# First version of a hand-synchronised token-embedding, distance-attention and soft-tree FFN kernel, pipelined in four groups across five engines

A Trainium2 kernel in raw Bass, reviewed for correctness before it was run.

## The reference

~~~python
import numpy as np
import jax
import jax.numpy as jnp
def _softmax(x, axis=-1):
    return jax.nn.softmax(x, axis=axis)
def _gelu(x):
    return jax.nn.gelu(x, approximate=True)
def _silu(x):
    return jax.nn.silu(x)
def _sigmoid(x):
    return jax.nn.sigmoid(x)
def _layernorm(x, axis=-1, eps=1e-05):
    m = jnp.mean(x, axis=axis, keepdims=True)
    v = jnp.var(x, axis=axis, keepdims=True)
    return (x - m) / jnp.sqrt(v + eps)
def _scatter_add(tgt, idx, src, axis=0):
    return tgt.at[idx].add(src)
def _segment_sum(src, seg, n):
    return jax.ops.segment_sum(src, seg, n)
kernel_name = 'mk_lm_tower_d1_tok_ids512_r4_4409b7'
def setup_inputs(seed: int=0):
    np.random.seed(seed)
    _w = jnp.asarray
    def _rec_inputs():
        import jax
        import jax.numpy as jnp
        _rk = jax.random.key(seed)
        x = jax.random.randint(jax.random.fold_in(_rk, 1), (16, 128), 0, 12564, jnp.int32)
        return x
    x = _rec_inputs()
    def _L0_tok_setup():
        import jax, jax.numpy as jnp
        import numpy as np
        VOCAB = 50257
        EMBED = 128
        key = jax.random.key(seed)
        k1, k2 = jax.random.split(key)
        x = jax.random.randint(k1, (8, 512), 0, VOCAB, dtype=jnp.int64 if jax.config.jax_enable_x64 else jnp.int32)
        w = jax.random.normal(k2, (VOCAB, EMBED), dtype=jnp.float32)
        return {'x': x, 'w': w}
    _L0_tok_all = _L0_tok_setup()
    _L0_tok_in = {k: v for k, v in _L0_tok_all.items() if k in ('w',)}
    del _L0_tok_all
    def _L0_attn_setup():
        import jax, jax.numpy as jnp
        import numpy as np
        B, N, IN_F, OUT_F, HEAD_D = (4, 1024, 128, 128, 64)
        THRESHOLD_LAMBDA_MIN = 0.001
        key = jax.random.key(seed)
        kx, kq, kk, kv = jax.random.split(key, 4)
        x = jax.random.normal(kx, (B, N, IN_F), dtype=jnp.float32)
        s = 1.0 / np.sqrt(IN_F)
        Wq = jax.random.uniform(kq, (HEAD_D, IN_F), dtype=jnp.float32, minval=-s, maxval=s)
        Wk = jax.random.uniform(kk, (HEAD_D, IN_F), dtype=jnp.float32, minval=-s, maxval=s)
        Wv = jax.random.uniform(kv, (OUT_F, IN_F), dtype=jnp.float32, minval=-s, maxval=s)
        log_lambda = jnp.zeros((1,), dtype=jnp.float32)
        return {'x': x, 'Wq': Wq, 'Wk': Wk, 'Wv': Wv, 'log_lambda': log_lambda}
    _L0_attn_all = _L0_attn_setup()
    _L0_attn_in = {k: v for k, v in _L0_attn_all.items() if k in ('Wq', 'Wk', 'Wv', 'log_lambda')}
    del _L0_attn_all
    def _L0_ffn_setup():
        import jax, jax.numpy as jnp
        import numpy as np
        DIM, DEPTH, MULT = (128, 3, 4)
        E = 2 ** DEPTH
        HID = MULT * DIM
        B, S = (4, 256)
        def _leaf_probs(flat_x, rw, rb):
            n_tok = flat_x.shape[0]
            leaf = jnp.ones((n_tok, 1), dtype=flat_x.dtype)
            for d in range(DEPTH):
                off, n = (2 ** d - 1, 2 ** d)
                logits = flat_x @ rw[off:off + n].T + rb[off:off + n]
                p = jax.nn.sigmoid(logits)
                leaf = (leaf[:, :, None] * jnp.stack([1.0 - p, p], axis=2)).reshape(n_tok, 2 * n)
            return leaf
        key = jax.random.key(seed)
        ks = jax.random.split(key, 7)
        sd = 1.0 / np.sqrt(DIM)
        sh = 1.0 / np.sqrt(HID)
        return {'x': jax.random.normal(ks[0], (B, S, DIM), dtype=jnp.float32), 'rw': jax.random.normal(ks[1], (E - 1, DIM), dtype=jnp.float32) * sd, 'rb': jax.random.normal(ks[2], (E - 1,), dtype=jnp.float32) * sd, 'w1': jax.random.normal(ks[3], (E, DIM, HID), dtype=jnp.float32) * sd, 'b1': jax.random.normal(ks[4], (E, HID), dtype=jnp.float32) * sd, 'w2': jax.random.normal(ks[5], (E, HID, DIM), dtype=jnp.float32) * sh, 'b2': jax.random.normal(ks[6], (E, DIM), dtype=jnp.float32) * sh}
    _L0_ffn_all = _L0_ffn_setup()
    _L0_ffn_in = {k: v for k, v in _L0_ffn_all.items() if k in ('rw', 'rb', 'w1', 'b1', 'w2', 'b2')}
    del _L0_ffn_all
    return {'x': x, 'L0_tok_w': _L0_tok_in['w'], 'L0_attn_Wq': _L0_attn_in['Wq'], 'L0_attn_Wk': _L0_attn_in['Wk'], 'L0_attn_Wv': _L0_attn_in['Wv'], 'L0_attn_log_lambda': _L0_attn_in['log_lambda'], 'L0_ffn_rw': _L0_ffn_in['rw'], 'L0_ffn_rb': _L0_ffn_in['rb'], 'L0_ffn_w1': _L0_ffn_in['w1'], 'L0_ffn_b1': _L0_ffn_in['b1'], 'L0_ffn_w2': _L0_ffn_in['w2'], 'L0_ffn_b2': _L0_ffn_in['b2']}
def reference(x, L0_tok_w, L0_attn_Wq, L0_attn_Wk, L0_attn_Wv, L0_attn_log_lambda, L0_ffn_rw, L0_ffn_rb, L0_ffn_w1, L0_ffn_b1, L0_ffn_w2, L0_ffn_b2):
    import jax
    import jax.numpy as jnp
    def _L0_tok_ref(x, w):
        import jax, jax.numpy as jnp
        import numpy as np
        VOCAB = 50257
        EMBED = 128
        return jnp.take(w, x, axis=0)
    def _L0_attn_ref(x, Wq, Wk, Wv, log_lambda):
        import jax, jax.numpy as jnp
        import numpy as np
        B, N, IN_F, OUT_F, HEAD_D = (4, 1024, 128, 128, 64)
        THRESHOLD_LAMBDA_MIN = 0.001
        Q = jnp.einsum('bni,di->bnd', x, Wq)
        K = jnp.einsum('bni,di->bnd', x, Wk)
        V = jnp.einsum('bni,oi->bno', x, Wv)
        q_sq = jnp.sum(Q * Q, axis=-1)
        k_sq = jnp.sum(K * K, axis=-1)
        cross = jnp.einsum('bnd,bmd->bnm', Q, K)
        dist_sq = jnp.maximum(q_sq[:, :, None] + k_sq[:, None, :] - 2.0 * cross, 0.0)
        lam = jnp.clip(jnp.exp(log_lambda[0]), THRESHOLD_LAMBDA_MIN, None)
        logits = -dist_sq / (2.0 * lam * lam)
        attn = jax.nn.softmax(logits, axis=-1)
        out = jnp.einsum('bnm,bmo->bno', attn, V)
        return out
    def _L0_ffn_ref(x, rw, rb, w1, b1, w2, b2):
        import jax, jax.numpy as jnp
        import numpy as np
        DIM, DEPTH, MULT = (128, 3, 4)
        E = 2 ** DEPTH
        HID = MULT * DIM
        B, S = (4, 256)
        def _leaf_probs(flat_x, rw, rb):
            n_tok = flat_x.shape[0]
            leaf = jnp.ones((n_tok, 1), dtype=flat_x.dtype)
            for d in range(DEPTH):
                off, n = (2 ** d - 1, 2 ** d)
                logits = flat_x @ rw[off:off + n].T + rb[off:off + n]
                p = jax.nn.sigmoid(logits)
                leaf = (leaf[:, :, None] * jnp.stack([1.0 - p, p], axis=2)).reshape(n_tok, 2 * n)
            return leaf
        b, s, dim = x.shape
        flat_x = x.reshape(b * s, dim)
        leaf_probs = _leaf_probs(flat_x, rw, rb)
        h = jnp.einsum('nd,edh->neh', flat_x, w1) + b1[None]
        h = jax.nn.gelu(h, approximate=False)
        y = jnp.einsum('neh,ehd->ned', h, w2) + b2[None]
        out = jnp.einsum('ned,ne->nd', y, leaf_probs)
        return out.reshape(b, s, dim)
    h = _L0_tok_ref(x, L0_tok_w)
    h = h + _L0_attn_ref(_layernorm(h, axis=-1), L0_attn_Wq, L0_attn_Wk, L0_attn_Wv, L0_attn_log_lambda)
    h = h + _L0_ffn_ref(_layernorm(h, axis=-1), L0_ffn_rw, L0_ffn_rb, L0_ffn_w1, L0_ffn_b1, L0_ffn_w2, L0_ffn_b2)
    return h
_drawn_inputs = setup_inputs
def setup_inputs(seed=0):
    import zlib
    import numpy as np
    out = dict(_drawn_inputs(seed))
    spreads = {}
    factors = {'L0_ffn_rb': 4.41, 'L0_ffn_b2': 3.03}
    for name, (base, spread) in spreads.items():
        noise = np.random.default_rng([zlib.crc32(name.encode()), seed]).standard_normal(out[name].shape)
        drawn = base * np.exp(spread * noise) if base else spread * noise
        out[name] = jnp.asarray(drawn.astype(out[name].dtype))
    for name, factor in factors.items():
        out[name] = (out[name] * factor).astype(out[name].dtype)
    return out
~~~

## The kernel

A first version; none has passed the check yet.

The kernel gathers token embeddings, applies layer norm and RBF-distance attention per sequence, then evaluates all eight experts of a depth-3 soft decision tree, with residuals added on chip. It handles sequences in four groups of four and overlaps the attention of group n with the expert matmuls of group n-1 in sixteen slots. Expert matmuls use float32r operands split into high and low parts, three products per tile, to keep near-fp32 accuracy. ScalarE and VectorE alternate in making the high half of each gelu tile so that neither engine limits the pipeline.

~~~python
import concourse.bass as bass
from concourse import mybir
from contextlib import ExitStack
def kernel_body(
    nc: bass.Bass,
    x: bass.AP,
    tok_w: bass.AP,
    wq: bass.AP,
    wk: bass.AP,
    wv: bass.AP,
    log_lambda: bass.AP,
    rw: bass.AP,
    rb: bass.AP,
    w1: bass.AP,
    b1: bass.AP,
    w2: bass.AP,
    b2: bass.AP,
    out: bass.AP,
):
    f32 = mybir.dt.float32
    f32r = mybir.dt.float32r
    i32 = mybir.dt.int32
    ALU = mybir.AluOpType
    ACT = mybir.ActivationFunctionType
    AX = mybir.AxisListType
    P = 128
    NB, S = x.shape
    D = tok_w.shape[1]
    HD = wq.shape[0]
    E, _, HID = w1.shape
    NODES = rw.shape[0]
    GB = 4
    G = NB // GB
    N = GB * S
    KT = HID // P
    UT = 2
    UPE = KT // UT
    U = E * UPE
    HS = 4
    AUG = HD + 2
    LN_EPS = 1e-5
    LAM_MIN = 0.001
    ROWS = NODES + E + E * KT
    assert S == P and D == P and N * 4 == 2048 and UPE == 2
    b1_rows = b1.rearrange("e (k p) -> (e k) p", p=P)
    w2_d = w2.rearrange("e (k p) d -> e p k d", p=P)
    out_d = out.rearrange("b p d -> p b d")
    leaf_d = nc.dram_tensor("leaf_scratch", (G, E, N), f32, kind="Internal").ap()
    ctx = ExitStack()
    with ctx:
        def sb(name, shape, dt=f32):
            return ctx.enter_context(nc.sbuf_tensor(name, shape, dt))
        def sem(name):
            return ctx.enter_context(nc.semaphore(name))
        ident = sb("ident", [P, P])
        ids_rows = sb("ids_rows", [32, S], i32)
        ids_cols = sb("ids_cols", [P, 32], i32)
        h = sb("h", [P, NB, D])
        wqk_rows = sb("wqk_rows", [P, D])
        wv_rows = sb("wv_rows", [P, D])
        small_rows = sb("small_rows", [P, D])
        wqkv_t = sb("wqkv_t", [P, 2 * HD + D])
        small_t = sb("small_t", [P, ROWS])
        rb_bc = sb("rb_bc", [P, NODES])
        lam = sb("lam", [P, 6])
        neg_half = sb("neg_half", [P, GB])
        w1_raw = sb("w1_raw", [P, E, HID])
        w2_raw = sb("w2_raw", [P, E, KT, D])
        w1_hi = sb("w1_hi", [P, E, HID], f32r)
        w1_lo = sb("w1_lo", [P, E, HID], f32r)
        w2_hi = sb("w2_hi", [P, E, KT, D], f32r)
        w2_lo = sb("w2_lo", [P, E, KT, D], f32r)
        stats = sb("stats", [P, GB, 6])
        meanvar = sb("meanvar", [P, GB, 2])
        veps = sb("veps", [P, GB])
        rstd = sb("rstd", [P, GB])
        xn = sb("xn", [P, GB, D])
        xn_t = sb("xn_t", [P, N])
        qk = sb("qk", [P, GB, 2, AUG])
        v = sb("v", [P, GB, D])
        sq = sb("sq", [P, GB, 2, HD])
        q_t = sb("q_t", [AUG, N])
        k_t = sb("k_t", [AUG, N])
        dist = sb("dist", [P, GB, S])
        dmin = sb("dmin", [P, GB])
        ebias = sb("ebias", [P, GB])
        prob = sb("prob", [P, GB, S])
        rowsum = sb("rowsum", [P, GB])
        rinv = sb("rinv", [P, GB])
        prob_t = sb("prob_t", [P, N])
        x_t = sb("x_t", [P, N])
        x_hi = sb("x_hi", [P, N], f32r)
        x_lo = sb("x_lo", [P, N], f32r)
        z = sb("z", [P, GB, NODES])
        th = sb("th", [P, GB, NODES])
        side = sb("side", [P, GB, NODES, 2])
        leaf2 = sb("leaf2", [P, GB, 2, 2])
        leaf3 = sb("leaf3", [P, GB, 4, 2])
        leaf_t = sb("leaf_t", [E, N])
        leaf_bc = sb("leaf_bc", [P, E, N])
        g_full = sb("g_full", [P, 2, UT * N])
        g_hi = sb("g_hi", [P, HS, UT * N], f32r)
        g_lo = sb("g_lo", [P, HS, UT * N], f32r)
        acc = sb("acc", [P, N])
        part = sb("part", [P, 2, N])
        out_sb = sb("out_sb", [P, GB, D])
        hid = [ctx.enter_context(nc.psum_tensor(f"hid{i}", [P, UT * N], f32)) for i in range(2)]
        y = [ctx.enter_context(nc.psum_tensor(f"y{i}", [P, N], f32)) for i in range(2)]
        pa = [ctx.enter_context(nc.psum_tensor(f"pa{i}", [P, N], f32)) for i in range(2)]
        ids_cleared = sem("ids_cleared")
        ids_in = sem("ids_in")
        ids_turned = sem("ids_turned")
        rows_in = sem("rows_in")
        consts_in = sem("consts_in")
        weights_in = [sem(f"weights_in{e}") for e in range(E)]
        gathered_first = sem("gathered_first")
        gathered_rest = sem("gathered_rest")
        ident_zero = sem("ident_zero")
        ident_ready = sem("ident_ready")
        consts_set = sem("consts_set")
        rows_turned = sem("rows_turned")
        proj_ready = sem("proj_ready")
        small_ready = sem("small_ready")
        lam_exp = sem("lam_exp")
        lam_step = sem("lam_step")
        w_hi_done = sem("w_hi_done")
        w_lo_done = sem("w_lo_done")
        ln_stats = sem("ln_stats")
        ln_var = sem("ln_var")
        ln_veps = sem("ln_veps")
        ln_rstd = sem("ln_rstd")
        ln_done = sem("ln_done")
        xn_turned = sem("xn_turned")
        xn_t_ready = sem("xn_t_ready")
        qkv_done = sem("qkv_done")
        qk_ready = sem("qk_ready")
        v_ready = sem("v_ready")
        sq_done = sem("sq_done")
        norms_done = sem("norms_done")
        qk_turned = sem("qk_turned")
        q_t_ready = sem("q_t_ready")
        k_t_ready = sem("k_t_ready")
        cross_done = sem("cross_done")
        dist_ready = sem("dist_ready")
        dmin_ready = sem("dmin_ready")
        ebias_ready = sem("ebias_ready")
        prob_ready = sem("prob_ready")
        rinv_ready = sem("rinv_ready")
        prob_turned = sem("prob_turned")
        prob_t_ready = sem("prob_t_ready")
        pv_done = sem("pv_done")
        h_ready = sem("h_ready")
        x_turned = sem("x_turned")
        x_t_ready = sem("x_t_ready")
        x_hi_ready = sem("x_hi_ready")
        x_lo_ready = sem("x_lo_ready")
        router_done = sem("router_done")
        z_ready = sem("z_ready")
        th_ready = sem("th_ready")
        side_ready = sem("side_ready")
        leaf2_ready = sem("leaf2_ready")
        leaf3_ready = sem("leaf3_ready")
        leaf_turned = sem("leaf_turned")
        leaf_t_ready = sem("leaf_t_ready")
        leaf_stored = sem("leaf_stored")
        leaf_first = sem("leaf_first")
        leaf_second = sem("leaf_second")
        up_done = sem("up_done")
        gelu_done = sem("gelu_done")
        g_hi_done = sem("g_hi_done")
        g_lo_done = sem("g_lo_done")
        down_done = sem("down_done")
        mixed = sem("mixed")
        added = sem("added")
        acc_turned = sem("acc_turned")
        out_ready = sem("out_ready")
        out_stored = sem("out_stored")
        rw_t = small_t[:, 0:NODES]
        def b2_t(e):
            return small_t[:, NODES + e:NODES + e + 1]
        def b1_t(e, k):
            c = NODES + E + e * KT + k
            return small_t[:, c:c + 1]
        neg_s = lam[:, 4:5]
        pos_s = lam[:, 5:6]
        def rows(g):
            return h[:, bass.ds(g * GB, GB), :]
        def hi_on_act(u):
            return u % 2 == 0
        block = ctx.enter_context(nc.Block())
        @block.sync
        def _(sp):
            sp.wait_ge(ids_cleared, 1)
            sp.dma_start(ids_rows[0:NB, :], x).then_inc(ids_in, 16)
            sp.dma_start(wqk_rows[0:HD, :], wq).then_inc(rows_in, 16)
            sp.dma_start(wqk_rows[HD:2 * HD, :], wk).then_inc(rows_in, 16)
            sp.dma_start(wv_rows[:, :], wv).then_inc(rows_in, 16)
            sp.dma_start(small_rows[0:NODES, :], rw).then_inc(rows_in, 16)
            sp.dma_start(small_rows[NODES:NODES + E, :], b2).then_inc(rows_in, 16)
            sp.dma_start(small_rows[NODES + E:ROWS, :], b1_rows).then_inc(rows_in, 16)
            for e in range(E):
                sp.dma_start(w1_raw[:, e, :], w1[e, :, :]).then_inc(weights_in[e], 16)
                sp.dma_start(w2_raw[:, e, :, :], w2_d[e, :, :, :]).then_inc(weights_in[e], 16)
            def spread_leaves(n, first):
                sp.wait_ge(leaf_t_ready, n + 1)
                sp.dma_start(leaf_d[bass.ds(n, 1), :, :].rearrange("a e t -> (a e) t"),
                             leaf_t[:, :]).then_inc(leaf_stored, 16)
                sp.wait_ge(leaf_stored, 16 * n + 16)
                for part_of, (done, e0) in enumerate(((leaf_first, 0), (leaf_second, E // 2))):
                    if not first:
                        sp.wait_ge(mixed, (n - 1) * E + e0 + E // 2)
                    src = leaf_d[bass.ds(n, 1), e0:e0 + E // 2, :].rearrange("a e t -> a (e t)")
                    sp.dma_start(leaf_bc[:, e0:e0 + E // 2, :].rearrange("p e t -> p (e t)"),
                                 src.to_broadcast([P, (E // 2) * N])).then_inc(done, 16)
            def store(g):
                sp.wait_ge(out_ready, g + 1)
                sp.dma_start(out_d[:, bass.ds(g * GB, GB), :], out_sb[:, :, :]).then_inc(out_stored, 16)
            spread_leaves(0, True)
            with sp.Fori(0, G - 1) as g:
                spread_leaves(g + 1, False)
                store(g)
            store(G - 1)
            sp.wait_ge(out_stored, 16 * G)
        @block.gpsimd
        def _(pool):
            nc.gpsimd.memset(ident[:, :], 0.0).then_inc(ident_zero, 1)
            nc.gpsimd.memset(neg_half[:, :], -0.5).then_inc(consts_set, 1)
            pool.wait_ge(ident_zero, 1)
            nc.gpsimd.affine_select(out=ident[:, :], in_=ident[:, :], compare_op=ALU.not_equal, fill=1.0,
                                    base=0, pattern=[[-1, P]], channel_multiplier=1).then_inc(ident_ready, 1)
            def gather(b, done):
                nc.gpsimd.indirect_dma_start(
                    out=h[:, b, :], out_offset=None, in_=tok_w,
                    in_offset=bass.IndirectOffsetOnAxis(ap=ids_cols[:, b:b + 1], axis=0)).then_inc(done, 16)
            def inverse_deviation(n, k):
                pool.wait_ge(consts_set, 1)
                pool.wait_ge(ln_var, 2 * n + k + 1)
                nc.gpsimd.tensor_scalar(veps[:, :], meanvar[:, :, 1], LN_EPS, None, ALU.add).then_inc(ln_veps, 1)
                pool.wait_ge(ln_veps, 2 * n + k + 1)
                nc.gpsimd.tensor_tensor(rstd[:, :], veps[:, :], neg_half[:, :], ALU.pow).then_inc(ln_rstd, 1)
            def weights_low(e):
                pool.wait_ge(w_hi_done, e + 1)
                nc.gpsimd.tensor_tensor(w1_lo[:, e, :], w1_raw[:, e, :], w1_hi[:, e, :].bitcast(f32), ALU.subtract)
                nc.gpsimd.tensor_tensor(w2_lo[:, e, :, :], w2_raw[:, e, :, :], w2_hi[:, e, :, :].bitcast(f32),
                                        ALU.subtract).then_inc(w_lo_done, 1)
            def add(g, e):
                pool.wait_ge(mixed, g * E + e + 1)
                if e > 1:
                    pool.wait_ge(added, g * (E - 1) + e - 1)
                nc.gpsimd.tensor_tensor(acc[:, :], acc[:, :], part[:, e % 2, :], ALU.add).then_inc(added, 1)
            pool.wait_ge(ids_turned, 1)
            pool.wait_ge(consts_set, 1)
            for b in range(GB):
                gather(b, gathered_first)
            inverse_deviation(0, 0)
            for e in range(3):
                weights_low(e)
            for b in range(GB, 2 * GB):
                gather(b, gathered_rest)
            inverse_deviation(0, 1)
            for e in range(3, E):
                weights_low(e)
                if e < 5:
                    for b in range(GB * (e - 1), GB * e):
                        gather(b, gathered_rest)
            def slots(g, n, ss, attention):
                for s in ss:
                    if s % 2 == 0 and s > 2:
                        add(g, s // 2 - 1)
                    if attention and s == 2:
                        inverse_deviation(n, 0)
                    if attention and s == 10:
                        inverse_deviation(n, 1)
            with pool.Fori(0, G - 1) as g:
                slots(g, g + 1, range(2, U), True)
                add(g, E - 1)
            slots(G - 1, G, range(2, U), False)
            add(G - 1, E - 1)
        @block.scalar
        def _(act):
            act.dma_start(rb_bc[:, :], rb.rearrange("(a n) -> a n", a=1).to_broadcast([P, NODES])).then_inc(consts_in, 16)
            act.dma_start(lam[:, 0:1], log_lambda.rearrange("(a n) -> a n", a=1).to_broadcast([P, 1])).then_inc(consts_in, 16)
            act.wait_ge(consts_in, 32)
            nc.scalar.activation(lam[:, 1:2], lam[:, 0:1], ACT.Exp).then_inc(lam_exp, 1)
            def turned(n):
                act.wait_ge(xn_turned, n + 1)
                nc.scalar.activation(xn_t[:, :], pa[0][:, :], ACT.Copy).then_inc(xn_t_ready, 1)
            def values(n):
                act.wait_ge(qkv_done, n + 1)
                for i in range(2):
                    src = pa[i][:, :].rearrange("p (b c) -> p b c", b=2)[:, :, 2 * HD:]
                    last = nc.scalar.activation(v[:, 2 * i:2 * i + 2, :], src, ACT.Copy)
                last.then_inc(v_ready, 1)
            def queries(n):
                act.wait_ge(qk_turned, n + 1)
                nc.scalar.activation(q_t[:, :], pa[0][0:AUG, :], ACT.Copy).then_inc(q_t_ready, 1)
            def softmax(n):
                act.wait_ge(ebias_ready, n + 1)
                for b in range(GB):
                    last = nc.scalar.activation(prob[:, b, :], dist[:, b, :], ACT.Exp, bias=ebias[:, b:b + 1],
                                                scale=neg_s, accum_out=rowsum[:, b:b + 1])
                last.then_inc(prob_ready, 1)
            def probs_turned(n):
                act.wait_ge(prob_turned, n + 1)
                nc.scalar.activation(prob_t[:, :], pa[1][:, :], ACT.Copy).then_inc(prob_t_ready, 1)
            def expert_input(n):
                act.wait_ge(x_turned, n + 1)
                nc.scalar.activation(x_t[:, :], pa[1][:, :], ACT.Copy).then_inc(x_t_ready, 1)
            def input_high(n, first):
                act.wait_ge(x_t_ready, n + 1)
                if not first:
                    act.wait_ge(up_done, n * U * UT)
                nc.scalar.activation(x_hi[:, :], x_t[:, :], ACT.Copy).then_inc(x_hi_ready, 1)
            def router_tanh(n):
                act.wait_ge(z_ready, n + 1)
                nc.scalar.activation(th[:, :, :], z[:, :, :], ACT.Tanh, scale=0.5).then_inc(th_ready, 1)
            def leaves_turned(n):
                act.wait_ge(leaf_turned, n + 1)
                nc.scalar.activation(leaf_t[:, :], pa[0][0:E, :], ACT.Copy).then_inc(leaf_t_ready, 1)
            def gelu(g, u, first=False):
                e, kp = u // UPE, u % UPE
                for t in range(UT):
                    act.wait_ge(up_done, (g * U + u) * UT + t + 1)
                    if t == 0 and (not first or u >= 2):
                        act.wait_ge(g_lo_done, g * U + u - 1)
                    last = nc.scalar.activation(g_full[:, u % 2, t * N:(t + 1) * N],
                                                hid[u % 2][:, t * N:(t + 1) * N], ACT.Gelu,
                                                bias=b1_t(e, kp * UT + t))
                last.then_inc(gelu_done, 1)
                if hi_on_act(u):
                    act.wait_ge(gelu_done, g * U + u + 1)
                    if not first or u >= HS:
                        act.wait_ge(down_done, g * U + u - HS + 1)
                    nc.scalar.activation(g_hi[:, u % HS, :], g_full[:, u % 2, :], ACT.Copy).then_inc(g_hi_done, 1)
            turned(0)
            values(0)
            queries(0)
            act.wait_ge(lam_step, 3)
            softmax(0)
            probs_turned(0)
            for e in range(E):
                act.wait_ge(weights_in[e], 32)
                nc.scalar.activation(w1_hi[:, e, :], w1_raw[:, e, :], ACT.Copy)
                nc.scalar.activation(w2_hi[:, e, :, :], w2_raw[:, e, :, :], ACT.Copy).then_inc(w_hi_done, 1)
                if e == 2:
                    expert_input(0)
                    input_high(0, True)
            router_tanh(0)
            leaves_turned(0)
            gelu(0, 0, True)
            gelu(0, 1, True)
            def slots(g, n, ss, attention, first):
                for s in ss:
                    if attention and s == 13:
                        expert_input(n)
                        input_high(n, False)
                    if s + 2 < U:
                        gelu(g, s + 2, first)
                    elif attention:
                        gelu(n, s + 2 - U)
                    if attention:
                        if s == 3:
                            turned(n)
                        if s == 4:
                            values(n)
                        if s == 6:
                            queries(n)
                        if s == 8:
                            softmax(n)
                        if s == 9:
                            probs_turned(n)
                        if s == 14:
                            router_tanh(n)
                        if s == 15:
                            leaves_turned(n)
            slots(0, 1, range(0, 2), False, True)
            with act.Fori(0, G - 1) as g:
                slots(g, g + 1, range(2, U), True, False)
                slots(g + 1, g + 2, range(0, 2), False, False)
            slots(G - 1, G, range(2, U), False, False)
        @block.vector
        def _(dve):
            dve.memset(ids_rows[:, :], 0).then_inc(ids_cleared, 1)
            dve.memset(qk[:, :, 0, HD + 1:HD + 2], 1.0)
            dve.memset(qk[:, :, 1, HD:HD + 1], 1.0)
            dve.wait_ge(ids_in, 16)
            for j in range(S // 32):
                last = dve.transpose(ids_cols[32 * j:32 * j + 32, :], ids_rows[:, 32 * j:32 * j + 32])
            last.then_inc(ids_turned, 1)
            def layer_norm(n, k):
                for b in range(GB):
                    last = dve.bn_stats(stats[:, b, :], h[:, bass.ds(n * GB + b, 1), :].rearrange("p a d -> p (a d)"))
                last.then_inc(ln_stats, 1)
                dve.wait_ge(gathered_first, 16 * GB)
                dve.wait_ge(ln_stats, 2 * n + k + 1)
                for b in range(GB):
                    last = dve.bn_aggr(meanvar[:, b, :], stats[:, b, :])
                last.then_inc(ln_var, 1)
            def normalize(n, k):
                dve.wait_ge(ln_rstd, 2 * n + k + 1)
                for b in range(GB):
                    last = dve.tensor_scalar(xn[:, b, :], h[:, bass.ds(n * GB + b, 1), :].rearrange("p a d -> p (a d)"),
                                             meanvar[:, b, 0:1], rstd[:, b:b + 1], ALU.subtract, ALU.mult)
                last.then_inc(ln_done, 1)
            def queries_keys(n):
                dve.wait_ge(qkv_done, n + 1)
                for i in range(2):
                    src = pa[i][:, :].rearrange("p (b c) -> p b c", b=2)[:, :, 0:2 * HD].rearrange("p b (j c) -> p b j c", j=2)
                    last = dve.tensor_copy(qk[:, 2 * i:2 * i + 2, :, 0:HD], src)
                last.then_inc(qk_ready, 1)
                dve.wait_ge(qk_ready, n + 1)
                for j, scale in ((0, 1.0), (1, 0.25)):
                    last = dve.scalar_tensor_tensor(out=sq[:, :, j, :], in0=qk[:, :, j, 0:HD], scalar=scale,
                                                    in1=qk[:, :, j, 0:HD], op0=ALU.mult, op1=ALU.mult)
                last.then_inc(sq_done, 1)
                dve.wait_ge(sq_done, n + 1)
                for j in range(2):
                    last = dve.tensor_reduce(qk[:, :, j, HD + j:HD + j + 1], sq[:, :, j, :], AX.X, ALU.add)
                last.then_inc(norms_done, 1)
            def keys(n):
                dve.wait_ge(qk_turned, n + 1)
                dve.tensor_copy(k_t[:, :], pa[1][0:AUG, :]).then_inc(k_t_ready, 1)
            def distances(n):
                dve.wait_ge(cross_done, n + 1)
                dve.tensor_scalar(dist[:, :, :].rearrange("p b m -> p (b m)"), pa[0][:, :], 0.0, None,
                                  ALU.max).then_inc(dist_ready, 1)
                dve.wait_ge(dist_ready, n + 1)
                dve.tensor_reduce(dmin[:, :], dist[:, :, :], AX.X, ALU.min).then_inc(dmin_ready, 1)
                dve.wait_ge(dmin_ready, n + 1)
                dve.tensor_scalar(ebias[:, :], dmin[:, :], pos_s, None, ALU.mult).then_inc(ebias_ready, 1)
            def attend(n):
                dve.wait_ge(prob_ready, n + 1)
                dve.reciprocal(rinv[:, :], rowsum[:, :]).then_inc(rinv_ready, 1)
                dve.wait_ge(rinv_ready, n + 1)
                dve.wait_ge(pv_done, n + 1)
                for b in range(GB):
                    hb = h[:, bass.ds(n * GB + b, 1), :].rearrange("p a d -> p (a d)")
                    last = dve.scalar_tensor_tensor(out=hb, in0=pa[0][:, b * D:(b + 1) * D], scalar=rinv[:, b:b + 1],
                                                    in1=hb, op0=ALU.mult, op1=ALU.add)
                last.then_inc(h_ready, 1)
                dve.wait_ge(gathered_first, 16 * GB)
                dve.wait_ge(h_ready, n + 1)
            def input_low(n, first):
                dve.wait_ge(x_hi_ready, n + 1)
                dve.tensor_tensor(x_lo[:, :], x_t[:, :], x_hi[:, :].bitcast(f32), ALU.subtract).then_inc(x_lo_ready, 1)
            def router_bias(n):
                dve.wait_ge(router_done, n + 1)
                src = pa[0][:, 0:GB * 8].rearrange("p (b c) -> p b c", b=GB)[:, :, 0:NODES]
                dve.tensor_tensor(z[:, :, :], src, rb_bc[:, :].unsqueeze(1).to_broadcast([P, GB, NODES]),
                                  ALU.add).then_inc(z_ready, 1)
            def leaves(n):
                dve.wait_ge(th_ready, n + 1)
                dve.tensor_scalar(side[:, :, :, 0], th[:, :, :], -0.5, 0.5, ALU.mult, ALU.add)
                dve.tensor_scalar(side[:, :, :, 1], th[:, :, :], 0.5, 0.5, ALU.mult, ALU.add).then_inc(side_ready, 1)
                dve.wait_ge(side_ready, n + 1)
                dve.tensor_tensor(leaf2[:, :, :, :], side[:, :, 0, :].unsqueeze(3).to_broadcast([P, GB, 2, 2]),
                                  side[:, :, 1:3, :], ALU.mult).then_inc(leaf2_ready, 1)
                dve.wait_ge(leaf2_ready, n + 1)
                dve.tensor_tensor(leaf3[:, :, :, :],
                                  leaf2[:, :, :, :].rearrange("p b i j -> p b (i j)").unsqueeze(3).to_broadcast([P, GB, 4, 2]),
                                  side[:, :, 3:7, :], ALU.mult).then_inc(leaf3_ready, 1)
            def split(g, u, first=False):
                if not hi_on_act(u):
                    dve.wait_ge(gelu_done, g * U + u + 1)
                    if not first or u >= HS:
                        dve.wait_ge(down_done, g * U + u - HS + 1)
                    dve.tensor_copy(g_hi[:, u % HS, :], g_full[:, u % 2, :]).then_inc(g_hi_done, 1)
                dve.wait_ge(g_hi_done, g * U + u + 1)
                dve.tensor_tensor(g_lo[:, u % HS, :], g_full[:, u % 2, :], g_hi[:, u % HS, :].bitcast(f32),
                                  ALU.subtract).then_inc(g_lo_done, 1)
            def mix(g, e, first=False):
                dve.wait_ge(down_done, g * U + UPE * (e + 1))
                if e == 0:
                    dve.wait_ge(leaf_first, 16 * g + 16)
                    if not first:
                        dve.wait_ge(acc_turned, g)
                if e == E // 2:
                    dve.wait_ge(leaf_second, 16 * g + 16)
                if e > 2:
                    dve.wait_ge(added, g * (E - 1) + e - 2)
                dst = acc[:, :] if e == 0 else part[:, e % 2, :]
                dve.scalar_tensor_tensor(out=dst, in0=y[e % 2][:, :], scalar=b2_t(e), in1=leaf_bc[:, e, :],
                                         op0=ALU.add, op1=ALU.mult).then_inc(mixed, 1)
            def finish(g, first=False):
                dve.wait_ge(acc_turned, g + 1)
                if not first:
                    dve.wait_ge(out_stored, 16 * g)
                dve.tensor_tensor(out_sb[:, :, :], pa[1][:, :].rearrange("p (b d) -> p b d", b=GB), rows(g),
                                  ALU.add).then_inc(out_ready, 1)
            dve.wait_ge(rows_turned, 1)
            wt = pa[0][:, 0:2 * HD + D]
            dve.tensor_copy(wqkv_t[:, 0:HD], wt[:, 0:HD])
            dve.tensor_scalar(wqkv_t[:, HD:2 * HD], wt[:, HD:2 * HD], -2.0, None, ALU.mult)
            dve.tensor_copy(wqkv_t[:, 2 * HD:], wt[:, 2 * HD:]).then_inc(proj_ready, 1)
            dve.tensor_copy(small_t[:, :], pa[0][:, 2 * P:2 * P + ROWS]).then_inc(small_ready, 1)
            dve.wait_ge(lam_exp, 1)
            dve.tensor_scalar(lam[:, 2:3], lam[:, 1:2], LAM_MIN, 2.0 ** 0.5, ALU.max, ALU.mult).then_inc(lam_step, 1)
            dve.wait_ge(lam_step, 1)
            dve.tensor_tensor(lam[:, 3:4], lam[:, 2:3], lam[:, 2:3], ALU.mult).then_inc(lam_step, 1)
            dve.wait_ge(gathered_first, 16 * GB)
            layer_norm(0, 0)
            dve.wait_ge(lam_step, 2)
            dve.reciprocal(lam[:, 5:6], lam[:, 3:4]).then_inc(consts_set, 1)
            dve.wait_ge(consts_set, 2)
            dve.tensor_scalar(lam[:, 4:5], lam[:, 5:6], -1.0, None, ALU.mult).then_inc(lam_step, 1)
            normalize(0, 0)
            queries_keys(0)
            keys(0)
            distances(0)
            attend(0)
            layer_norm(0, 1)
            normalize(0, 1)
            input_low(0, True)
            router_bias(0)
            leaves(0)
            split(0, 0, True)
            split(0, 1, True)
            def slots(g, n, ss, attention, first):
                for s in ss:
                    if s % 2 == 0 and s > 0:
                        mix(g, s // 2 - 1, first)
                    if s == 0 and not first:
                        mix(g - 1, E - 1)
                    if attention:
                        if s == 2:
                            dve.wait_ge(gathered_rest, 16 * (NB - GB))
                            layer_norm(n, 0)
                            normalize(n, 0)
                        if s == 4:
                            queries_keys(n)
                        if s == 6:
                            keys(n)
                        if s == 7:
                            distances(n)
                        if s == 10:
                            attend(n)
                            layer_norm(n, 1)
                            normalize(n, 1)
                        if s == 13:
                            input_low(n, False)
                            router_bias(n)
                        if s == 14:
                            leaves(n)
                    if s == 1 and not first:
                        finish(g - 1)
                    if s + 2 < U:
                        split(g, s + 2, first)
                    elif attention:
                        split(n, s + 2 - U)
            slots(0, 1, range(0, 2), False, True)
            with dve.Fori(0, G - 1) as g:
                slots(g, g + 1, range(2, U), True, False)
                slots(g + 1, g + 2, range(0, 2), False, False)
            slots(G - 1, G, range(2, U), False, False)
            mix(G - 1, E - 1)
            finish(G - 1)
        @block.tensor
        def _(pe):
            mm, turn = nc.tensor.matmul, nc.tensor.transpose
            pe.wait_ge(ident_ready, 1)
            pe.wait_ge(rows_in, 16 * 6)
            turn(pa[0][:, 0:P], wqk_rows[:, :], ident[:, :])
            turn(pa[0][:, P:2 * P], wv_rows[:, :], ident[:, :])
            turn(pa[0][:, 2 * P:2 * P + ROWS], small_rows[0:ROWS, :], ident[0:ROWS, 0:ROWS]).then_inc(rows_turned, 1)
            def norm_turned(n, k):
                pe.wait_ge(ln_done, 2 * n + k + 1)
                dst = pa[k]
                for b in range(GB):
                    last = turn(dst[:, b * P:(b + 1) * P], xn[:, b, :], ident[:, :])
                last.then_inc((xn_turned, x_turned)[k], 1)
            def project(n, first=False):
                pe.wait_ge(xn_t_ready, n + 1)
                if not first:
                    pe.wait_ge(out_ready, n - 1)
                for b in range(GB):
                    c = (b % 2) * (2 * HD + D)
                    last = mm(pa[b // 2][:, c:c + 2 * HD + D], xn_t[:, b * P:(b + 1) * P], wqkv_t[:, :],
                              start=True, stop=True)
                last.then_inc(qkv_done, 1)
            def qk_turn(n):
                pe.wait_ge(v_ready, n + 1)
                pe.wait_ge(norms_done, n + 1)
                for j in range(2):
                    for b in range(GB):
                        last = turn(pa[j][0:AUG, b * P:(b + 1) * P], qk[:, b, j, :], ident[:, :])
                last.then_inc(qk_turned, 1)
            def distances(n):
                pe.wait_ge(q_t_ready, n + 1)
                pe.wait_ge(k_t_ready, n + 1)
                for b in range(GB):
                    last = mm(pa[0][:, b * P:(b + 1) * P], q_t[:, b * P:(b + 1) * P], k_t[:, b * P:(b + 1) * P],
                              start=True, stop=True)
                last.then_inc(cross_done, 1)
            def probs_turn(n):
                pe.wait_ge(prob_ready, n + 1)
                for b in range(GB):
                    last = turn(pa[1][:, b * P:(b + 1) * P], prob[:, b, :], ident[:, :])
                last.then_inc(prob_turned, 1)
            def attend(n):
                pe.wait_ge(prob_t_ready, n + 1)
                for b in range(GB):
                    last = mm(pa[0][:, b * D:(b + 1) * D], prob_t[:, b * P:(b + 1) * P], v[:, b, :], start=True, stop=True)
                last.then_inc(pv_done, 1)
            def router(n):
                pe.wait_ge(x_t_ready, n + 1)
                for b in range(GB):
                    last = mm(pa[0][:, 8 * b:8 * b + NODES], x_t[:, b * P:(b + 1) * P], rw_t, start=True, stop=True)
                last.then_inc(router_done, 1)
            def leaf_turn(n):
                pe.wait_ge(leaf3_ready, n + 1)
                for b in range(GB):
                    last = turn(pa[0][0:E, b * P:(b + 1) * P], leaf3[:, b, :, :].rearrange("p i j -> p (i j)"), ident[:, :])
                last.then_inc(leaf_turned, 1)
            def up(g, u, first=False):
                e, kp = u // UPE, u % UPE
                if kp == 0:
                    pe.wait_ge(w_hi_done, e + 1)
                    pe.wait_ge(w_lo_done, e + 1)
                if u == 0:
                    pe.wait_ge(x_hi_ready, g + 1)
                    pe.wait_ge(x_lo_ready, g + 1)
                if not first or u >= 2:
                    pe.wait_ge(gelu_done, g * U + u - 1)
                for t in range(UT):
                    k = kp * UT + t
                    dst = hid[u % 2][:, t * N:(t + 1) * N]
                    w_hi, w_lo = w1_hi[:, e, k * P:(k + 1) * P], w1_lo[:, e, k * P:(k + 1) * P]
                    mm(dst, w_hi, x_hi[:, :], start=True, stop=False)
                    mm(dst, w_lo, x_hi[:, :], start=False, stop=False)
                    mm(dst, w_hi, x_lo[:, :], start=False, stop=True).then_inc(up_done, 1)
            def down(g, u, first=False):
                e, kp = u // UPE, u % UPE
                dst = y[e % 2][:, :]
                pe.wait_ge(g_hi_done, g * U + u + 1)
                if kp == 0 and (not first or e >= 2):
                    pe.wait_ge(mixed, g * E + e - 1)
                for t in range(UT):
                    k = kp * UT + t
                    mm(dst, w2_hi[:, e, k, :], g_hi[:, u % HS, t * N:(t + 1) * N], start=k == 0, stop=False)
                    mm(dst, w2_lo[:, e, k, :], g_hi[:, u % HS, t * N:(t + 1) * N], start=False, stop=False)
                pe.wait_ge(g_lo_done, g * U + u + 1)
                for t in range(UT):
                    k = kp * UT + t
                    last = mm(dst, w2_hi[:, e, k, :], g_lo[:, u % HS, t * N:(t + 1) * N], start=False, stop=k == KT - 1)
                last.then_inc(down_done, 1)
            def sum_turn(g):
                pe.wait_ge(added, (g + 1) * (E - 1))
                for b in range(GB):
                    last = turn(pa[1][:, b * P:(b + 1) * P], acc[:, b * P:(b + 1) * P], ident[:, :])
                last.then_inc(acc_turned, 1)
            pe.wait_ge(small_ready, 1)
            norm_turned(0, 0)
            pe.wait_ge(proj_ready, 1)
            project(0, True)
            qk_turn(0)
            distances(0)
            probs_turn(0)
            attend(0)
            norm_turned(0, 1)
            router(0)
            up(0, 0, True)
            leaf_turn(0)
            up(0, 1, True)
            def slots(g, n, ss, attention, first):
                for s in ss:
                    if s + 2 < U:
                        up(g, s + 2, first)
                    elif attention:
                        up(n, s + 2 - U)
                    if attention:
                        if s == 3:
                            norm_turned(n, 0)
                        if s == 4:
                            project(n)
                        if s == 6:
                            qk_turn(n)
                        if s == 7:
                            distances(n)
                        if s == 9:
                            probs_turn(n)
                        if s == 10:
                            attend(n)
                        if s == 12:
                            norm_turned(n, 1)
                        if s == 13:
                            router(n)
                        if s == 15:
                            leaf_turn(n)
                    if s == 1 and not first:
                        sum_turn(g - 1)
                    down(g, s, first)
            slots(0, 1, range(0, 2), False, True)
            with pe.Fori(0, G - 1) as g:
                slots(g, g + 1, range(2, U), True, False)
                slots(g + 1, g + 2, range(0, 2), False, False)
            slots(G - 1, G, range(2, U), False, False)
            sum_turn(G - 1)
_INS = ['x', 'L0_tok_w', 'L0_attn_Wq', 'L0_attn_Wk', 'L0_attn_Wv', 'L0_attn_log_lambda',
        'L0_ffn_rw', 'L0_ffn_rb', 'L0_ffn_w1', 'L0_ffn_b1', 'L0_ffn_w2', 'L0_ffn_b2']
_OUTS = [((16, 128, 128), 'float32')]
def kernel(**inputs):
    import numpy as _np
    import concourse.bacc as _bacc
    from concourse import mybir as _mybir
    from concourse.bass_utils import run_bass_kernel_spmd as _run
    nc = _bacc.Bacc("TRN2", target_bir_lowering=False, num_devices=1)
    arrays, args = {}, []
    for name in _INS:
        a = _np.ascontiguousarray(inputs[name])
        arrays[f"in_{name}_dram"] = a
        args.append(nc.dram_tensor(f"in_{name}_dram", a.shape, _mybir.dt.from_np(a.dtype), kind="ExternalInput").ap())
    for i, (shape, dtype) in enumerate(_OUTS):
        dt = _mybir.dt.from_np(_np.dtype(dtype))
        args.append(nc.dram_tensor(f"out_{i}_dram", shape, dt, kind="ExternalOutput").ap())
    kernel_body(nc, *args)
    r = _run(nc, [arrays], core_ids=[0])
    got = tuple(r.results[0][f"out_{i}_dram"] for i in range(len(_OUTS)))
    return got[0]
~~~

## The check

The check is the build for the chip, then a run in the instruction-level simulator with its race detector on. The run must end, and the outputs must be finite and agree with the reference within bounds. The ways it can end:

A. it passes
B. a data race: two accesses to the same memory (SBUF, PSUM or DRAM) that nothing orders, a PSUM bank conflict among them
C. a semaphore race: a wait that different increments can meet, or an increment or clear that is not ordered with a wait and can change what the wait sees
D. deadlock or hang: instructions wait on each other for ever, whether the build finds the cycle, the simulator stops, or the run times out
E. NaN or inf turns up in an output or on the way
F. wrong values: finite, but they differ from the reference by more than the check allows
G. a read of memory that was never written or still holds another tile's data, or an access out of bounds
H. the build refuses the kernel: no space, an operand or instruction that the hardware rules do not allow, or a check of the builder such as low-precision accumulation
I. the chip stops the program with an error

## The review, before the run

**Space.** SBUF adds up to about 206,000 bytes per partition, below the 208 KiB usable. PSUM is 4 banks for `hid`, 2 for `y` and 2 for `pa`, which is all eight. There are 75 semaphores.

**DMA counts.** These match:
- `rows_in` gets 6×16 and PE waits for 96.
- `weights_in[e]` gets 32 and ACT waits for 32.
- `gathered_first` reaches 64 and `gathered_rest` 12×16 = 192.
- `leaf_bc` is refilled in halves behind `mixed` at (n-1)·8+4 and (n-1)·8+8.
- `out_sb` is guarded by `out_stored`.

**`pa` banks.** Each rewrite follows the last reader:
- `project(n)` waits `out_ready` n-1 for `pa[1]`.
- `qk_turn` waits both `v_ready` and `norms_done`.
- `norm_turned(n, 0)` follows `leaves_turned(n-1)` through `gelu_done` in `up(g, 5)`.

One soft spot remains. `values` (ACT) and `queries_keys` (DVE) both start on `qkv_done` and read the same two banks unordered. The Trainium skill's PSUM page counts two reading engines on one bank as a collision. A detector that looks only for a write would pass it.

**`y`, `hid`, `part`, `acc`.** `down` waits `mixed` g·8+e-1, `up` waits `gelu_done` g·16+u-1, and `mix` waits `added` g·7+e-2. `mix(g, 0)` waits `acc_turned`. All counts fit.

**Deadlock.** Slots 2, 4, 6–10 and 12–15 were walked on all engines. Every wait is met by work issued in the same or an earlier slot. At start-up, `inverse_deviation(0, 1)` needs `w_hi_done` 3, and ACT gives it before `expert_input(0)`.

**`consts_set`.** Two engines increment it. The DVE reciprocal follows `gathered_first`, whose gathers follow `pool.wait_ge(consts_set, 1)`. The two increments are therefore ordered, and this one is safe.

**`g_hi_done`.** This is the place that deserves the least trust. ACT increments it for even u and DVE for odd u, while consumers wait on the running count g·U+u+1. That works only if the increments arrive in order of u.
- ACT(u-1) before DVE(u), u odd, is ordered: `split(g, u-1)` waits `g_hi_done` for u-1 before DVE goes on.
- DVE(u) before ACT(u+1) is not ordered. `gelu(g, u+1)` waits only `g_lo_done` ≥ g·U+u, which covers units up to u-1. Its other waits are `up_done`, its own `gelu_done`, and `down_done` for unit u-3. None mentions DVE's copy of unit u.

Numbers at the start: after `split(0, 0)`, `g_lo_done` is 1. ACT may run `gelu(0, 2)` and its `g_hi` copy while DVE is still in `dve.tensor_copy(g_hi[:, 1, :], ...)`. Units 0 and 2, both from ACT, make the count 2.

Two waits for 2 can then pass without unit 1:
- `pe.wait_ge(g_hi_done, g * U + u + 1)` in `down(0, 1)`.
- The same wait in `split(0, 1)`, which should cover DVE's read of its own fresh output.

PE could read `g_hi` slot 1 half written, and DVE could subtract stale data. The hole recurs at every odd unit. It widens at slot 7, where DVE does `distances(n)` before `split(g, 9)` while ACT may finish unit 10. Even units are safe: ACT(u) comes before DVE(u+1), as above, and `gelu(g, u+2)` waits `g_lo_done` ≥ g·U+u+1, which covers unit u.

**Layout and numerics.** The augmented distance (k scaled by -2, its norm by 0.25), the tree order, the `b1`/`b2` columns and the final transposes match the reference. Gelu is the exact form. Every byte read is written first: the `qk` ones columns are memset, and `ids_rows` is cleared.

**Build.** The `tensor_tensor` power on GpSimd and the int32 DVE transpose are small unknowns.

Chances: A 0.10, B 0.18, C 0.58, D 0.02, E 0.01, F 0.04, G 0.01, H 0.05, I 0.01.

Forecast: C

## The result

The version failed with a data race.

~~~text
PsumBankConflict: PSUM bank conflict (core 0): Activation READ(pa0) and the earlier DVE READ(pa0) both use PSUM bank 6, partitions 0-31, and nothing orders them: the earlier instruction is DVE instruction #28 and engine Activation is only synchronized with DVE instructions through #27. Two engines may not access one 2048-byte PSUM bank within the same 32-partition quadrant at the same time, reads included and whether or not their bytes overlap (here partitions 0-127 on DVE and 0-127 on Activation): the bank is one single-ported RAM per partition and the hardware does not arbitrate. On trn2 the NEFF runs to completion and NRT reports TRAINIUM_NC_ERROR_TYPE_PSUM_COLLISION (NRT_EXEC_COMPLETED_WITH_ERR, code 1004), a colliding read can return corrupted data and a colliding Activation or DVE write is mostly dropped; measured for every pairing of a PE write, an Activation read or write and a DVE read or write in one block, clean across quadrants and across banks. Order the two with a semaphore wait, or put them on different banks. (neuron-cc's scheduler fences such pairs, in a pass concourse does not run; Tile serializes the accesses to each PSUM bank.)
Prior Instruction I-784 : DVE TensorCopy wait:S[qkv_done]>=1 out=[dt.float32@qk_set:[[528, 128], [66, 4], [1, 64]]] in=[dt.float32@pa0_set:[[512, 128], [256, 2], [1, 128]]] 
Current Instruction I-324 : ACT Activation wait:S[qkv_done]>=1 out=[dt.float32@v_set:[[512, 128], [1, 256]]] in=[dt.float32@pa0_set+128:[[512, 128], [256, 2], [1, 128]], 0, 1, 0] func=ActivationFunctionType.Copy 
~~~

## The repair

A later version passed the same check. Against the failing version:

~~~diff
--- before.py
+++ after.py
@@ -71,7 +71,8 @@
         w2_hi = sb("w2_hi", [P, E, KT, D], f32r)
         w2_lo = sb("w2_lo", [P, E, KT, D], f32r)
         stats = sb("stats", [P, GB, 6])
-        meanvar = sb("meanvar", [P, GB, 2])
+        moment = sb("moment", [P, 5, GB])
+        mean = sb("mean", [P, GB])
         veps = sb("veps", [P, GB])
         rstd = sb("rstd", [P, GB])
         xn = sb("xn", [P, GB, D])
@@ -126,8 +127,9 @@
         w_hi_done = sem("w_hi_done")
         w_lo_done = sem("w_lo_done")
         ln_stats = sem("ln_stats")
+        ln_sums = sem("ln_sums")
+        ln_moments = sem("ln_moments")
         ln_var = sem("ln_var")
-        ln_veps = sem("ln_veps")
         ln_rstd = sem("ln_rstd")
         ln_done = sem("ln_done")
         xn_turned = sem("xn_turned")
@@ -167,7 +169,8 @@
         leaf_second = sem("leaf_second")
         up_done = sem("up_done")
         gelu_done = sem("gelu_done")
-        g_hi_done = sem("g_hi_done")
+        g_hi_act = sem("g_hi_act")
+        g_hi_dve = sem("g_hi_dve")
         g_lo_done = sem("g_lo_done")
         down_done = sem("down_done")
         mixed = sem("mixed")
@@ -187,6 +190,9 @@
             return h[:, bass.ds(g * GB, GB), :]
         def hi_on_act(u):
             return u % 2 == 0
+        def wait_high(engine, g, u):
+            alike = [w for w in range(U) if hi_on_act(w) == hi_on_act(u)]
+            engine.wait_ge(g_hi_act if hi_on_act(u) else g_hi_dve, g * len(alike) + alike.index(u) + 1)
         block = ctx.enter_context(nc.Block())
         @block.sync
         def _(sp):
@@ -233,10 +239,7 @@
                     out=h[:, b, :], out_offset=None, in_=tok_w,
                     in_offset=bass.IndirectOffsetOnAxis(ap=ids_cols[:, b:b + 1], axis=0)).then_inc(done, 16)
             def inverse_deviation(n, k):
-                pool.wait_ge(consts_set, 1)
                 pool.wait_ge(ln_var, 2 * n + k + 1)
-                nc.gpsimd.tensor_scalar(veps[:, :], meanvar[:, :, 1], LN_EPS, None, ALU.add).then_inc(ln_veps, 1)
-                pool.wait_ge(ln_veps, 2 * n + k + 1)
                 nc.gpsimd.tensor_tensor(rstd[:, :], veps[:, :], neg_half[:, :], ALU.pow).then_inc(ln_rstd, 1)
             def weights_low(e):
                 pool.wait_ge(w_hi_done, e + 1)
@@ -287,10 +290,7 @@
                 nc.scalar.activation(xn_t[:, :], pa[0][:, :], ACT.Copy).then_inc(xn_t_ready, 1)
             def values(n):
                 act.wait_ge(qkv_done, n + 1)
-                for i in range(2):
-                    src = pa[i][:, :].rearrange("p (b c) -> p b c", b=2)[:, :, 2 * HD:]
-                    last = nc.scalar.activation(v[:, 2 * i:2 * i + 2, :], src, ACT.Copy)
-                last.then_inc(v_ready, 1)
+                nc.scalar.activation(v[:, :, :].rearrange("p b d -> p (b d)"), pa[1][:, :], ACT.Copy).then_inc(v_ready, 1)
             def queries(n):
                 act.wait_ge(qk_turned, n + 1)
                 nc.scalar.activation(q_t[:, :], pa[0][0:AUG, :], ACT.Copy).then_inc(q_t_ready, 1)
@@ -331,7 +331,7 @@
                     act.wait_ge(gelu_done, g * U + u + 1)
                     if not first or u >= HS:
                         act.wait_ge(down_done, g * U + u - HS + 1)
-                    nc.scalar.activation(g_hi[:, u % HS, :], g_full[:, u % 2, :], ACT.Copy).then_inc(g_hi_done, 1)
+                    nc.scalar.activation(g_hi[:, u % HS, :], g_full[:, u % 2, :], ACT.Copy).then_inc(g_hi_act, 1)
             turned(0)
             values(0)
             queries(0)
@@ -391,23 +391,28 @@
                 for b in range(GB):
                     last = dve.bn_stats(stats[:, b, :], h[:, bass.ds(n * GB + b, 1), :].rearrange("p a d -> p (a d)"))
                 last.then_inc(ln_stats, 1)
-                dve.wait_ge(gathered_first, 16 * GB)
                 dve.wait_ge(ln_stats, 2 * n + k + 1)
-                for b in range(GB):
-                    last = dve.bn_aggr(meanvar[:, b, :], stats[:, b, :])
-                last.then_inc(ln_var, 1)
+                dve.tensor_tensor(moment[:, 0, :], stats[:, :, 1], stats[:, :, 4], ALU.add)
+                dve.tensor_tensor(moment[:, 1, :], stats[:, :, 1], stats[:, :, 4], ALU.subtract)
+                dve.tensor_tensor(moment[:, 2, :], stats[:, :, 2], stats[:, :, 5], ALU.add).then_inc(ln_sums, 1)
+                dve.wait_ge(ln_sums, 2 * n + k + 1)
+                dve.tensor_scalar(mean[:, :], moment[:, 0, :], 0.5, None, ALU.mult)
+                dve.scalar_tensor_tensor(out=moment[:, 3, :], in0=moment[:, 1, :], scalar=0.25, in1=moment[:, 1, :],
+                                         op0=ALU.mult, op1=ALU.mult)
+                dve.tensor_scalar(moment[:, 4, :], moment[:, 2, :], 1.0 / D, LN_EPS, ALU.mult,
+                                  ALU.add).then_inc(ln_moments, 1)
+                dve.wait_ge(ln_moments, 2 * n + k + 1)
+                dve.tensor_tensor(veps[:, :], moment[:, 3, :], moment[:, 4, :], ALU.add).then_inc(ln_var, 1)
             def normalize(n, k):
                 dve.wait_ge(ln_rstd, 2 * n + k + 1)
                 for b in range(GB):
                     last = dve.tensor_scalar(xn[:, b, :], h[:, bass.ds(n * GB + b, 1), :].rearrange("p a d -> p (a d)"),
-                                             meanvar[:, b, 0:1], rstd[:, b:b + 1], ALU.subtract, ALU.mult)
+                                             mean[:, b:b + 1], rstd[:, b:b + 1], ALU.subtract, ALU.mult)
                 last.then_inc(ln_done, 1)
             def queries_keys(n):
                 dve.wait_ge(qkv_done, n + 1)
-                for i in range(2):
-                    src = pa[i][:, :].rearrange("p (b c) -> p b c", b=2)[:, :, 0:2 * HD].rearrange("p b (j c) -> p b j c", j=2)
-                    last = dve.tensor_copy(qk[:, 2 * i:2 * i + 2, :, 0:HD], src)
-                last.then_inc(qk_ready, 1)
+                dve.tensor_copy(qk[:, :, :, 0:HD],
+                                pa[0][:, :].rearrange("p (b j c) -> p b j c", b=GB, j=2)).then_inc(qk_ready, 1)
                 dve.wait_ge(qk_ready, n + 1)
                 for j, scale in ((0, 1.0), (1, 0.25)):
                     last = dve.scalar_tensor_tensor(out=sq[:, :, j, :], in0=qk[:, :, j, 0:HD], scalar=scale,
@@ -464,8 +469,8 @@
                     dve.wait_ge(gelu_done, g * U + u + 1)
                     if not first or u >= HS:
                         dve.wait_ge(down_done, g * U + u - HS + 1)
-                    dve.tensor_copy(g_hi[:, u % HS, :], g_full[:, u % 2, :]).then_inc(g_hi_done, 1)
-                dve.wait_ge(g_hi_done, g * U + u + 1)
+                    dve.tensor_copy(g_hi[:, u % HS, :], g_full[:, u % 2, :]).then_inc(g_hi_dve, 1)
+                wait_high(dve, g, u)
                 dve.tensor_tensor(g_lo[:, u % HS, :], g_full[:, u % 2, :], g_hi[:, u % HS, :].bitcast(f32),
                                   ALU.subtract).then_inc(g_lo_done, 1)
             def mix(g, e, first=False):
@@ -573,9 +578,9 @@
                 if not first:
                     pe.wait_ge(out_ready, n - 1)
                 for b in range(GB):
-                    c = (b % 2) * (2 * HD + D)
-                    last = mm(pa[b // 2][:, c:c + 2 * HD + D], xn_t[:, b * P:(b + 1) * P], wqkv_t[:, :],
-                              start=True, stop=True)
+                    tok = slice(b * P, (b + 1) * P)
+                    mm(pa[0][:, tok], xn_t[:, tok], wqkv_t[:, 0:2 * HD], start=True, stop=True)
+                    last = mm(pa[1][:, tok], xn_t[:, tok], wqkv_t[:, 2 * HD:], start=True, stop=True)
                 last.then_inc(qkv_done, 1)
             def qk_turn(n):
                 pe.wait_ge(v_ready, n + 1)
@@ -631,7 +636,7 @@
             def down(g, u, first=False):
                 e, kp = u // UPE, u % UPE
                 dst = y[e % 2][:, :]
-                pe.wait_ge(g_hi_done, g * U + u + 1)
+                wait_high(pe, g, u)
                 if kp == 0 and (not first or e >= 2):
                     pe.wait_ge(mixed, g * E + e - 1)
                 for t in range(UT):
~~~

## Which parts matter

Each of these was run through the same check:

- only the part of the repair at lines 236 to 293 (from `pool.wait_ge(consts_set, 1)`) of the failing version: read memory that it had not written, or went out of bounds ("RuntimeError: Attempt to read data for sbuf tensor veps (id: 26) accessed memory that's uninitialized")

## Why

**The fault.** `project(n)` packs two sequences into each PSUM bank. With `c = (b % 2) * (2 * HD + D)` and destination `pa[b // 2][:, c:c + 2 * HD + D]`, `pa[0]` holds q, k and v of sequences 0 and 1. `pa[1]` holds those of sequences 2 and 3. Each sequence takes 256 fp32 columns, so two fill a 2048-byte bank.

Two engines then empty both banks. On ScalarE, `values(n)` waits `qkv_done` n+1 and reads columns `2 * HD:` of each half of `pa[0]`, then of `pa[1]`. On VectorE, `queries_keys(n)` waits the same `qkv_done` n+1 and reads columns `0:2 * HD` in the same bank order. The bytes are disjoint, but the bank and the partitions are the same. Neither function waits on the other before its reads. `v_ready` and `norms_done` are awaited only by PE, in `qk_turn`.

**How the message comes about.** `hid` takes four banks and `y` two, so `pa[0]` is bank 6, as reported. Both printed instructions wait `S[qkv_done]>=1`, so n = 0, the prologue, and both inputs are `pa0_set`, so i = 0. DVE #28 is the `tensor_copy` of q and k. ACT is synchronised with DVE only through #27, the last instruction of `normalize(0, 0)`, because its links to DVE so far are the PE increments of `xn_turned` and `qkv_done`. Both cover DVE work before the projection, not DVE work after it. The same pair exists on `pa[1]` and in slot 4 of every loop trip.

**What removes it.** Three edits act together:
- `project` now issues two matmuls per sequence. `wqkv_t[:, 0:2 * HD]` goes to `pa[0]` and `wqkv_t[:, 2 * HD:]` goes to `pa[1]`.
- `values` reads only `pa[1]`.
- `queries_keys` reads only `pa[0]`.

After `qkv_done` each engine has a bank to itself, so no order is needed. This is a cure: the shared access is gone. `qk_turn` still waits for both readers before PE overwrites the banks. `queries` and `keys` already followed this one-bank-per-engine rule.

**What is not part of it.** Splitting `g_hi_done` into `g_hi_act` and `g_hi_dve` with `wait_high` does not touch `pa`. By reading, it closes a separate hole. ACT's unit u+1 waits `g_lo_done` only for units up to u-1, so its increment could stand in for DVE's unit u. The failing run stopped before any message about this.

Replacing `bn_aggr` by the `moment` arithmetic, moving `veps` to VectorE, and dropping `ln_veps`, the repeated `consts_set` wait and the `gathered_first` wait in `layer_norm` do not touch these bank reads either.

**What the part run shows.** The part at lines 236 to 293 contains the GpSimd change and the `values` change. Alone it reads `veps` uninitialised, because it deletes the GpSimd write of `veps` without the VectorE write that replaces it. That read comes before `normalize(0, 0)`, hence before `project(0)` and the bank reads. The run therefore says nothing for or against the bank cure.

**Not settled.** The three bank edits were not run alone, so whether they suffice to pass is open. What the checker would have said about `g_hi_done`, and why the layer norm was rewritten, is also not shown. Making VectorE wait `v_ready` before its two copies should order the pair without a new layout (not run).

## On a chip

Yes, if the two reads overlap in time, which the code permits because both start on `qkv_done`. The Trainium skill's PSUM page records ScalarE reads against VectorE reads of one bank and quadrant, at disjoint columns too, raising the collision error on trn2, with colliding readers mostly getting wrong data; the run still ends, with status 1004. This kernel was not run on a chip.

## The review in hindsight

The review found the exact pair and cited the right rule: `values` and `queries_keys` "both start on `qkv_done` and read the same two banks unordered". It then set the finding aside with "A detector that looks only for a write would pass it." Nothing supported that picture of the detector. The PSUM page it had just cited counts read against read, and the list of outcomes puts a PSUM bank conflict under B. So it named the cause and chose another letter.

The section opened with "Each rewrite follows the last reader", a test of writes against reads. Two readers on one bank need their own test.

Code order also spoke against ranking C first. `values(0)` precedes `gelu(0, 0)` on ScalarE, and `queries_keys(0)` precedes `split(0, 0)` on VectorE. The unordered bank reads therefore come before the first increment of `g_hi_done`.

The `g_hi_done` analysis holds by reading, and the repair gives each engine its own semaphore. No run shown reached it.

## What to carry to other kernels

In hand-synchronised code, list for every PSUM bank all the engines that touch it between two PE writes, and require an order between each pair that shares a 32-partition quadrant of it, reads against reads included and disjoint columns too. When one semaphore releases two engines at once, check that none of the accesses they make before something orders them share a bank, not just the first ones. Laying out matmul outputs by consumer, one bank per reading engine, removes the need for a wait between the readers; PE must still wait for each reader before it overwrites that bank. When a part of a change moves the writer of a buffer to another engine, the deletion and the new write must travel together, as the uninitialised `veps` showed.
